# A change to a kernel

A Trainium2 kernel in raw Bass. Each change is traced through the code before it is run; then its result is given, and at the end why.

## The inputs

From the reference program:

~~~python
kernel_name = 'mk_adj_resnorm_d2_adj_r2_71ba31'
~~~

The reference program's inputs, by name, type and shape:

~~~text
x: float32 [128, 128, 128]
adj: float32 [128, 128]
L0_gnn_Wg0: float32 [128, 128]
L0_gnn_bg0: float32 [128]
L0_gnn_Wg1: float32 [128, 128]
L0_gnn_bg1: float32 [128]
L0_gnn_Wih: float32 [4, 512, 128]
L0_gnn_Whh: float32 [4, 512, 128]
L0_gnn_bih: float32 [4, 512]
L0_gnn_bhh: float32 [4, 512]
L1_gnn_W_lin: float32 [128, 128]
L1_gnn_W_val: float32 [128, 128]
L1_gnn_a: float32 [4, 32]
L1_gnn_W_out: float32 [128, 128]
L1_gnn_src: int32 [256]
L1_gnn_dst: int32 [256]
~~~

## The kernel

This version passes the check below. Parts that the changes do not touch are left out, as marked.

~~~python
from contextlib import ExitStack
import concourse.bass as bass
from concourse import mybir
from concourse.alu_op_type import AluOpType as ALU
F32 = mybir.dt.float32
F32R = mybir.dt.float32r
I32 = mybir.dt.int32
ACT = mybir.ActivationFunctionType
AX = mybir.AxisListType
P = 128
BANK = 512
SKIPS = 4
GATES = 4
# ... lines 14 to 16 left out
SLOPE = 0.2
FLT_MAX = 3.4028234e38
BT = 4
GNN_SLOTS = 4
def loop(engine, first, end):
    return engine.bass.Fori(first, end, engines=(engine.engine,), hint_back_edge=True)
class LstmPhase:
    def __init__(self, p, batches, pairs, n_batch, items_before, f_before):
        self.p, self.batches, self.pairs = p, batches, pairs
# ... lines 26 to 45 left out
    for p, batches, pairs in ((1, 4, 4), (2, 8, 2), (3, 8, 2), (4, 16, 2)):
# ... lines 47 to 49 left out
def front(nc, hT_hi, hT_lo, ident, adj_sb, psum, x, adj, Wg0, bg0, Wg1, bg1, Wih, Whh, bih, bhh):
# ... lines 51 to 55 left out
    with ExitStack() as ctx:
        def sb(name, shape, dt=F32):
            return ctx.enter_context(nc.sbuf_tensor(name, shape, dt))
        def sem(name):
            return ctx.enter_context(nc.semaphore(name))
# ... lines 61 to 63 left out
        ones = sb("ones", [P, 1])
# ... lines 65 to 72 left out
        bias = sb("bias", [P, SKIPS * GATES])
# ... lines 74 to 103 left out
        CREDIT = 2
        hi_bt = hT_hi[:, :].rearrange("p (b t) -> p b t", t=P)
        lo_bt = hT_lo[:, :].rearrange("p (b t) -> p b t", t=P)
        def windows_at(ph, view, it, tile, t):
            first = (it * (2 * ph.pairs) + tile) * ph.batches
# ... lines 109 to 141 left out
        def _(pe):
# ... lines 143 to 151 left out
            for p in range(SKIPS):
                pe.wait_ge(w_loaded[p % 2], 32 * (p // 2 + 1))
                for j in range(2):
                    if p >= 1:
                        pe.wait_ge(w_lo_ready, 2 * (p - 1) + j + 1)
                    for g in range(GATES):
                        mm = pe.transpose(psum[:, 4 + j, g * P:(g + 1) * P], w_raw[:, p % 2, j, g, :], ident[:, :])
# ... lines 159 to 163 left out
            with loop(pe, 0, gnn_iters) as it:
                for s in range(GNN_SLOTS):
                    pe.wait_ge(x_loaded[s], it * 16 + 16)
                    for b in range(BT):
                        mm = pe.matmul(psum[:, 2 * s, b * P:(b + 1) * P], x_tile[s][:, b, :], adjT[:, :], start=True, stop=True)
                    mm.then_inc(ax_psum, 1)
                for s in range(GNN_SLOTS):
# ... lines 171 to 174 left out
                    for b in range(BT):
                        mm = pe.matmul(out[:, b * P:(b + 1) * P], axT[s][:, b * P:(b + 1) * P], wg0[:, :], start=False,
                                       stop=(b == BT - 1), skip_group_check=True)
                    mm.then_inc(h1_psum, 1)
                for s in range(GNN_SLOTS):
                    pe.wait_ge(h1_ready, it * GNN_SLOTS + s + 1)
                    for b in range(BT):
                        mm = pe.matmul(psum[:, 2 * s, b * P:(b + 1) * P], h1[s][:, b, :], adjT[:, :], start=True, stop=True)
# ... lines 183 to 189 left out
            for ph in phases:
                with loop(pe, 0, ph.iters) as it:
                    for tile, t, k, forgets in ph.body():
# ... lines 193 to 200 left out
                        for g in order:
# ... lines 202 to 205 left out
                            mm = pe.matmul(out, wl, xh, start=False, stop=(t == 0))
# ... lines 207 to 219 left out
        def _(act):
# ... lines 221 to 225 left out
            with loop(act, 0, gnn_iters) as it:
# ... lines 227 to 229 left out
                for s in range(GNN_SLOTS):
                    act.wait_ge(ah_psum, it * GNN_SLOTS + s + 1)
                    act.activation(ahT[s], psum[:, 2 * s, :], ACT.Copy).then_inc(ahT_ready, 1)
                for s in range(GNN_SLOTS):
                    act.wait_ge(h2_psum, it * GNN_SLOTS + s + 1)
                    cols = bass.ds(it * (GNN_SLOTS * TW) + s * TW, TW)
                    act.activation(hT_hi[:, cols], psum[:, 2 * s + 1, :], ACT.Relu).then_inc(h2_hi, 1)
            act.wait_ge(b_ready, 1)
            act.wait_ge(h1_ready, tiles)
            for ph in phases:
                with loop(act, 0, ph.iters) as it:
# ... lines 241 to 245 left out
                    for tile, t, k, forgets in ph.body():
# ... lines 247 to 249 left out
                        for g in ((I, G, O) if t == 0 else (F, I, G, O)):
                            act.wait_ge(gate_psum[g], nf if g == F else n + 1)
                            if g == O:
                                act.wait_ge(h_mul, n + (CREDIT - 1))
# ... lines 254 to 270 left out
        def _(dve):
            dve.memset(ones[:, :], 1.0).then_inc(ones_ready, 1)
            dve.memset(start[:, 0:1], 0.0).then_inc(h2_done, GNN_SLOTS)
            dve.memset(start[:, 1:2], 0.0).then_inc(gates_read, CREDIT)
            dve.memset(start[:, 2:3], 0.0).then_inc(h_done, CREDIT)
            dve.memset(start[:, 3:4], 0.0).then_inc(h_mul, CREDIT)
# ... lines 277 to 279 left out
            dve.tensor_tensor(b_sum[:, :], b_raw[:, 0, :], b_raw[:, 1, :], ALU.add).then_inc(b_summed, 1)
# ... lines 281 to 285 left out
            dve.tensor_copy(bias[:, :], psum[:, 2, 0:SKIPS * GATES]).then_inc(b_ready, 1)
# ... lines 287 to 302 left out
            for ph in phases:
                with loop(dve, 0, ph.iters) as it:
                    def place(tile, t, k):
# ... lines 306 to 309 left out
                    def split(tile, t, k):
                        n = it * ph.per_iter + (ph.items_before + k)
                        hi, lo, full = place(tile, t, k)
                        dve.wait_ge(h_mul, n + (CREDIT + 1))
# ... lines 314 to 317 left out
                    for tile, t, k, forgets in ph.body():
# ... lines 319 to 322 left out
                        if t > 0:
                            dve.wait_ge(f_ready, nf)
                            dve.tensor_tensor(c, c, gate[s][F][:, 0:ph.width], ALU.mult).then_inc(fc_done, 1)
# ... lines 326 to 330 left out
                        else:
# ... lines 332 to 334 left out
                            dve.tensor_tensor(c, c, i_g, ALU.add).then_inc(c_ready, 1)
# ... lines 336 to 339 left out
                        dve.tensor_tensor(h_full[s][:, 0:ph.width], gate[s][O][:, 0:ph.width], tanh_c[s][:, 0:ph.width],
                                          ALU.mult).then_inc(h_mul, 1)
# ... lines 342 to 347 left out
def back(nc, hT_hi, hT_lo, ident, adj_sb, psum, x, W_lin, W_val, a, W_out, src, dst, out):
# ... lines 349 to 351 left out
    HEADS, DH = a.shape
    E = src.shape[0]
    EC = E // P
    GROUP = P // HEADS
    groups = B // GROUP
    pairs = GROUP // BT // 2
    GT = 2 * pairs
    KEPT = 2 * pairs + 1
    kept_from = [(1 + g * pairs) % KEPT for g in range(groups)]
# ... lines 361 to 365 left out
    with ExitStack() as ctx:
        def sb(name, shape, dt=F32):
            return ctx.enter_context(nc.sbuf_tensor(name, shape, dt))
        def sem(name):
            return ctx.enter_context(nc.semaphore(name))
        x1_kept = sb("x1_kept", [P, KEPT * 2 * BT, P])
        room = sb("room", [P, 2 * EC * TW + 2 * TW])
        space, taken = [x1_kept[:, :, :].rearrange("p b d -> p (b d)")], [0]
        def part(width):
            taken[0] += width
            return space[0][:, taken[0] - width:taken[0]]
        edge_row_i = part(2 * E).bitcast(I32).rearrange("p (j e) -> p j e", j=2)
        edge_col_i = sb("edge_col_i", [P, 2, EC], I32)
        edge_row = part(2 * E).rearrange("p (j e) -> p j e", j=2)
        edge_col = sb("edge_col", [P, EC, 2])
        count_i = part(E).bitcast(I32)
        count = part(E)
        index_i = sb("index_i", [P, EC], I32)
        index = sb("index", [P, EC])
        key_row = part(E)
        key_col = sb("key_col", [P, EC])
        less = part(E)
        rank = sb("rank", [P, EC])
        permute = part(EC * E).rearrange("p (c e) -> p c e", c=EC)
        spread = part(2 * EC * P).rearrange("p (j c n) -> p j c n", j=2, c=EC)
        sorted_row = part(2 * E).rearrange("p (j e) -> p j e", j=2)
# ... lines 392 to 421 stand in the diff
        moments = sb("moments", [P, 2, BT, 2])
        var_eps = sb("var_eps", [P, 2, BT])
        rstd = sb("rstd", [P, 2, BT])
        minus_mean = sb("minus_mean", [P, 2, BT])
        shift = sb("shift", [P, 2, BT])
        taken[0] = 0
# ... lines 428 to 458 stand in the diff
            with loop(engine, 0, pairs - 1) as j:
                yield j, False
            yield pairs - 1, last
        @block.sync
        def _(sp):
            for s in range(2):
                sp.dma_start(x_res[:, s], x[s * BT:(s + 1) * BT].rearrange("b t d -> t b d")).then_inc(x_loaded[s], 16)
            with loop(sp, 0, tiles // 2 - 1) as it:
                for s in range(2):
                    sp.wait_ge(S["y_done"], 2 * it + s + 1)
                    sp.dma_start(x_res[:, s], x[bass.ds((2 * it + 2 + s) * BT, BT)].rearrange("b t d -> t b d")).then_inc(x_loaded[s], 16)
        @block.gpsimd
        def _(pool):
            for j, e in enumerate((src, dst)):
                pool.dma_start(edge_row_i[:, j, :], e.rearrange("(a e) -> a e", a=1).broadcast_to([P, E])).then_inc(S["rows_loaded"], 16)
# ... lines 474 to 496 stand in the diff
                    cols = bass.ds((k + s) * TW, TW)
# ... lines 498 to 504 stand in the diff
                with loop(pool, 0, pairs - (phase == "edges" and g == groups - 1)) as j:
                    if phase == "edges":
# ... lines 507 to 521 stand in the diff
                for c in range(EC):
                    pe.matmul(psum[:, 2, j * E:(j + 1) * E], spread[:, j, c, :], permute[:, c, :], start=(c == 0), stop=(c == EC - 1))
            for r in range(EC):
                for c in range(EC):
                    mm = pe.matmul(psum[:, 3, 2 * r:2 * r + 2], permute[:, c, r * P:(r + 1) * P], edge_col[:, c, :],
                                   start=(c == 0), stop=(c == EC - 1))
            mm.then_inc(S["rows_psum"], 1)
            pe.wait_ge(S["onehots"], 2)
            for c in range(EC):
# ... lines 531 to 540 stand in the diff
                    mm = pe.transpose(psum[:, T_BANK + s, b * P:(b + 1) * P], hsum[:, s, b, :], ident[:, :])
                mm.then_inc(S["t_psum"], 1)
            def turn_x1(k, s):
                pe.wait_ge(S["x1_done"], k + 1)
                for b in range(BT):
                    mm = pe.transpose(psum[:, T_BANK + s, b * P:(b + 1) * P], y[:, s, b, :], ident[:, :])
                mm.then_inc(S["xt_psum"], 1)
            def project(k, s, h):
                pe.wait_ge(S["xT_ready"], k + 1)
                pe.wait_ge(S["xv_ready"], 2 * k + (h + 1))
                for b in range(2):
# ... lines 552 to 574 stand in the diff
                project(k, 0, 0)
# ... lines 576 to 603 stand in the diff
                    out_c = psum[:, VG_BANK + 2 * s + c, :]
                    to = to_r[:, c * P:(c + 1) * P]
                    pe.matmul(out_c, to, hi_t[:, bass.ds(k * BT, BT), :], start=True, stop=False)
                    mm = pe.matmul(out_c, to, lo_t[:, bass.ds(k * BT, BT), :], start=False, stop=True)
                mm.then_inc(S["vg_psum"], 1)
            def sum_by_source(k, s):
                pe.wait_ge(S["va_ready"], k + 1)
                for b in range(BT):
                    for c in range(EC):
                        mm = pe.matmul(psum[:, YT_BANK + s, b * P:(b + 1) * P], va[:, s, c, b * P:(b + 1) * P],
                                       from_node[:, c, :], start=(c == 0), stop=(c == EC - 1))
                mm.then_inc(S["yt_psum"], 1)
            def output(k, s):
                pe.wait_ge(S["yT_ready"], k + 1)
                pe.wait_ge(S["o_read"], k + 1)
                for b in range(BT):
                    mm = pe.matmul(psum[:, O_BANK + s, b * P:(b + 1) * P], yT[:, s, b * P:(b + 1) * P], w_outT[:, :],
                                   start=True, stop=True)
                mm.then_inc(S["o_psum"], 1)
            def mix_pair(g, j, last):
                k = tile_of(g, j, 0)
                for s in range(2):
                    sum_by_source(k + s, s)
                if not last:
                    for s in range(2):
                        value_gather(tile_of(g, j, 2 + s), j, s)
                for s in range(2):
                    output(k + s, s)
            for s in range(2):
                turn_h(s, s)
            for s in range(2):
                turn_x1(s, s)
            mixed = 0
# ... lines 637 to 662 stand in the diff
                    pe.wait_ge(S["xT_ready"], min(started * GT + 2, tiles))
                    pe.wait_ge(S["xv_ready"], 2 * started * GT + CREDIT)
                    pe.wait_ge(S["row_copied"], started)
                    for s in range(2):
                        value_gather(tile_of(g, 0, s), 0, s)
                    for j, last in steps(pe, True):
                        mix_pair(g, j, last)
                    mixed += 1
        @block.scalar
        def _(act):
            act.wait_ge(S["eps_done"], 1)
            act.activation(log_adj[:, :], adj_edge[:, :], ACT.Ln).then_inc(S["log_done"], 1)
            def half_bank(h):
# ... lines 676 to 687 stand in the diff
            def copy_yT(g, j):
                for s in range(2):
                    act.wait_ge(S["yt_psum"], tile_of(g, j, s) + 1)
                    act.activation(yT[:, s, :], psum[:, YT_BANK + s, :], ACT.Copy).then_inc(S["yT_ready"], 1)
            def normalize_and_store(g, j):
# ... lines 693 to 709 stand in the diff
                if phase == "edges":
                    if g > 0:
                        act.wait_ge(S["below_max"], g)
                        act.activation(row_d[:, :], row_c[:, :], ACT.Exp).then_inc(S["exp_done"], 1)
                    for j, last in steps(act, g == groups - 1):
# ... lines 715 to 731 stand in the diff
                else:
                    copy_yT(g, 0)
                    for j, last in steps(act, True):
                        if not last:
                            copy_yT(g, j + 1)
                        normalize_and_store(g, j)
            for s in range(2):
                act.wait_ge(stored[s], 16 * (tiles // 2))
        @block.vector
        def _(dve):
            dve.memset(ones[:, :], 1.0).then_inc(S["ones_done"], 1)
# ... lines 743 to 758 stand in the diff
            for j in range(2):
                dve.tensor_copy(edge_col[:, :, j], edge_col_i[:, j, :]).then_inc(S["ecol_done"], 1)
            dve.wait_ge(S["iota_done"], 2)
            dve.tensor_copy(count[:, :], count_i[:, :]).then_inc(S["tables_f"], 1)
            dve.tensor_copy(index[:, :], index_i[:, :]).then_inc(S["tables_f"], 1)
            dve.wait_ge(S["tables_f"], 3)
            dve.wait_ge(S["ecol_done"], 2)
            dve.scalar_tensor_tensor(out=key_row[:, :], in0=edge_row[:, 0, :], scalar=float(E), in1=count[:, :],
                                     op0=ALU.mult, op1=ALU.add).then_inc(S["key_done"], 1)
            dve.scalar_tensor_tensor(out=key_col[:, :], in0=edge_col[:, :, 0], scalar=float(E), in1=index[:, :],
                                     op0=ALU.mult, op1=ALU.add).then_inc(S["key_done"], 1)
            for c in range(EC):
                for j in range(2):
                    dve.tensor_scalar(spread[:, j, c, :], ones[:, :], edge_col[:, c, j:j + 1], None, ALU.mult).then_inc(S["spreads"], 1)
            dve.wait_ge(S["key_done"], 2)
            for c in range(EC):
                if c:
                    dve.wait_ge(S["ranks"], c)
                dve.tensor_scalar(less[:, :], key_row[:, :], key_col[:, c:c + 1], 0.0, ALU.is_lt, ALU.add,
# ... lines 778 to 782 left out
            dve.tensor_copy(sorted_row, psum[:, 2, :].rearrange("p (j e) -> p j e", j=2)).then_inc(S["rows_ready"], 1)
            dve.tensor_copy(sorted_col[:, :, :], psum[:, 3, 0:2 * EC].rearrange("p (c j) -> p c j", j=2)).then_inc(S["rows_ready"], 1)
            dve.memset(same_f[:, 0:1], 0.0)
            dve.memset(same_b[:, E - 1:E], 0.0).then_inc(S["rows_ready"], 1)
            dve.wait_ge(S["rows_ready"], 3)
            for j in range(2):
                dve.tensor_scalar(at_node[:, j, :], sorted_row[:, j, :], index[:, 0:1], None, ALU.is_equal).then_inc(S["onehots"], 1)
# ... lines 790 to 792 left out
            op.then_inc(S["onehots"], 1)
            dve.wait_ge(S["onehots"], 3)
            dve.tensor_copy(to_r[:, :], at_node[:, 1, :])
            dve.tensor_tensor(ends[:, :], at_node[:, 0, :], at_node[:, 1, :], ALU.add)
            dve.tensor_tensor(same_f[:, 1:E], sorted_row[:, 0, 1:E], sorted_row[:, 0, 0:E - 1], ALU.is_equal)
            dve.tensor_tensor(same_b[:, 0:E - 1], sorted_row[:, 0, 1:E], sorted_row[:, 0, 0:E - 1], ALU.is_equal).then_inc(S["sames"], 1)
            dve.wait_ge(S["sames"], 1)
            for same, cap in ((same_f, row_a), (same_b, row_b)):
                dve.tensor_scalar(cap[:, :], same[:, :], 2.0, -1.0, ALU.mult, ALU.add).then_inc(S["shifted"], 1)
            dve.wait_ge(S["shifted"], 2)
            for sign, cap in ((row_a, cap_f), (row_b, cap_b)):
                dve.tensor_scalar(cap[:, :], sign[:, :], FLT_MAX, None, ALU.mult).then_inc(S["caps"], 1)
            dve.wait_ge(S["adj_psum"], 1)
            for c in range(EC):
                if c:
                    dve.wait_ge(S["adj_done"], c)
                dve.tensor_tensor_reduce(less[:, 0:P], psum[:, 4, c * P:(c + 1) * P], to_node[:, c, :], 1.0, 0.0,
                                         ALU.mult, ALU.add, rank[:, c:c + 1]).then_inc(S["adj_done"], 1)
            dve.wait_ge(S["adj_done"], EC)
            dve.tensor_scalar(adj_edge[:, :], rank[:, :], LOG_EPS, None, ALU.add).then_inc(S["eps_done"], 1)
# ... lines 813 to 833 stand in the diff
                dve.wait_ge(S["x1_kept_ready"], k + 1)
                if mixed:
                    dve.wait_ge(stored[s], mixed * (16 * pairs))
                dve.tensor_tensor(y[:, s], psum[:, T_BANK + s, :].rearrange("p (b d) -> p b d", b=BT), x_res[:, s],
                                  ALU.add).then_inc(S["y_done"], 1)
# ... lines 839 to 854 stand in the diff
                dve.wait_ge(S["max_b"], g + 1)
                dve.tensor_tensor(row_c[:, :], rows[:, :], row_b[:, :], SUB).then_inc(S["below_max"], 1)
                dve.wait_ge(S["exp_done"], g + 1)
                dve.tensor_tensor_scan(row_a[:, :], same_f[:, :], row_d[:, :], 0.0, ALU.mult, ALU.add).then_inc(S["sum_f"], 1)
                dve.wait_ge(S["sum_f"], g + 1)
                dve.tensor_tensor_scan(row_b[:, ::-1], cap_b[:, ::-1], row_a[:, ::-1], 0.0, ALU.min, ALU.max).then_inc(S["sum_b"], 1)
                dve.wait_ge(S["sum_b"], g + 1)
                dve.reciprocal(row_c[:, :], row_b[:, :]).then_inc(S["recip_done"], 1)
                dve.wait_ge(S["recip_done"], g + 1)
# ... lines 864 to 870 stand in the diff
                for c in range(EC):
                    w = attn[:, c, bass.ds(j * (2 * BT * HEADS) + (2 * ahead + s) * BT * HEADS, BT * HEADS)]
                    op = dve.tensor_tensor(va[:, s, c, :].rearrange("p (r d) -> p r d", d=DH),
                                           psum[:, VG_BANK + 2 * s + c, :].rearrange("p (r d) -> p r d", d=DH),
                                           w.unsqueeze(2).broadcast_to([P, BT * HEADS, DH]), ALU.mult)
                op.then_inc(S["va_ready"], 1)
            def mix_pair(g, j, last):
# ... lines 878 to 894 stand in the diff
            for s in range(2):
                keep(s, s, x1_kept[:, kept_from[0] * 2 * BT + s * BT:kept_from[0] * 2 * BT + (s + 1) * BT, :])
            mixed = 0
            for phase, g in phases:
                if phase == "edges":
                    if g > 0:
                        softmax(g - 1)
# ... lines 902 to 923 stand in the diff
                        softmax(g)
                else:
                    if g == groups - 1:
                        attention_out(g)
                    for s in range(2):
                        weight_values(tile_of(g, 0, s), 0, s, 0)
                    for j, last in steps(dve, True):
                        mix_pair(g, j, last)
                    mixed += 1
def program(nc, x, adj, Wg0, bg0, Wg1, bg1, Wih, Whh, bih, bhh, W_lin, W_val, a, W_out, src, dst, out):
    B = x.shape[0]
    with ExitStack() as ctx:
        hT_hi = ctx.enter_context(nc.sbuf_tensor("hT_hi", [P, B * P], F32R))
        hT_lo = ctx.enter_context(nc.sbuf_tensor("hT_lo", [P, B * P], F32R))
        ident = ctx.enter_context(nc.sbuf_tensor("ident", [P, P], F32))
        adj_sb = ctx.enter_context(nc.sbuf_tensor("adj_sb", [P, P], F32))
        psum = ctx.enter_context(nc.psum_tensor("psum", [P, 8, BANK], F32))
        front(nc, hT_hi, hT_lo, ident, adj_sb, psum, x, adj, Wg0, bg0, Wg1, bg1, Wih, Whh, bih, bhh)
        back(nc, hT_hi, hT_lo, ident, adj_sb, psum, x, W_lin, W_val, a, W_out, src, dst, out)
# ... lines 943 to 957 left out
~~~

## The check

Each version is built for the chip and then run in the instruction-level simulator with its race detector on. The run must end, and the outputs must be finite and agree with the reference within bounds. A version can fail by a data race, a semaphore race, a deadlock, NaN or inf, wrong values, a read of memory that it has not written, or a refusal by the build. The simulator fills memory that was never written with NaN and refuses most reads of bytes that still belong to an earlier tile. The race detector takes semaphore waits and drains, with what follows from them, as order. Queue order serves between TensorE's matmuls and transposes, except in the row-tile case below; on another engine it does not order a compute instruction's write after an earlier compute instruction's read, whatever the distance. It also counts as data races, when nothing orders them, two engines on one PSUM bank and 32-partition quadrant, reads included; two matmuls from different row tiles of one tiling mode into one bank and quadrant; and two Pool instructions in which different Q7 cores both read or both write the same 16 partitions, the cores being counted from each operand's start partition. A wait on an engine's compute instruction covers its earlier compute instructions. Most reads of SBUF or PSUM bytes last written under another tensor's name are refused, padding included.

## Change 1, to the kernel above

~~~diff
--- before.py
+++ after.py
@@ -392,30 +392,33 @@
         sorted_col = sb("sorted_col", [P, EC, 2])
         at_node = part(2 * E).rearrange("p (j e) -> p j e", j=2)
         to_r = sb("to_r", [P, E], F32R)
-        ends = sb("ends", [P, E])
+        ends = sb("ends", [P, E], F32R)
         from_node = sb("from_node", [P, EC, P])
         to_node = part(EC * P).rearrange("p (c n) -> p c n", c=EC)
         adj_edge = sb("adj_edge", [P, EC])
         log_adj = sb("log_adj", [P, EC])
-        log_diag = sb("log_diag", [P, EC, P])
+        log_diag = part(EC * P).rearrange("p (c e) -> p c e", c=EC)
+        log_row = sb("log_row", [P, E])
         same_f, same_b = sb("same_f", [P, E]), part(E)
         cap_f, cap_b = sb("cap_f", [P, E]), sb("cap_b", [P, E])
         ones = sb("ones2", [P, P])
         minus_half = sb("minus_half", [P, BT])
         eps = sb("eps", [P, BT])
         zero = sb("zero", [P, BT])
-        start = sb("start2", [P, 8])
+        START = 12
+        start = sb("start2", [P, START])
         w_nat = part(3 * P).rearrange("p (j d) -> p j d", j=3)
         w_qv = sb("w_qv", [P, 2 * P])
         w_outT = sb("w_outT", [P, P])
-        a_diag = sb("a_diag", [P, HEADS])
-        a_relu = sb("a_relu", [P, HEADS])
-        a_lin = sb("a_lin", [P, HEADS])
-        w_lin_a = sb("w_lin_a", [P, HEADS])
+        PAIR_ROWS = 2 * BT * HEADS
+        A_COL = PAIR_ROWS - HEADS
+        a_wide = sb("a_wide", [P, A_COL + P])
         space[0], taken[0] = room, 0
         hsum = part(2 * TW).rearrange("p (s b t) -> p s b t", s=2, b=BT)
-        relu_z = part(4 * E).rearrange("p (h b e) -> p h b e", h=2, b=2)
-        xq = part(4 * P).rearrange("p (h b d) -> p h b d", h=2, b=2)
+        leaky = part(4 * E).rearrange("p (h b e) -> p h b e", h=2, b=2)
+        row_b, row_c, row_d = (part(E) for n in "bcd")
+        xq_hi = sb("xq_hi", [P, 2, 2, P], F32R)
+        xq_lo = sb("xq_lo", [P, 2, 2, P], F32R)
         x_res = sb("x_res", [P, 2, BT, P])
         y = sb("y", [P, 2, BT, P])
         stats = sb("stats", [P, 2, BT, 6])
@@ -428,31 +431,30 @@
         va = part(2 * EC * TW).rearrange("p (s c w) -> p s c w", s=2, c=EC)
         yT = part(2 * TW).rearrange("p (s w) -> p s w", s=2)
         x1T = sb("x1T", [P, 2, TW])
-        node_score = sb("node_score", [P, P])
-        row_a, row_b, row_c, row_d = (sb(f"row_{n}", [P, E]) for n in "abcd")
+        row_a = sb("row_a", [P, E])
         attn = sb("attn", [P, EC, P])
-        score = sb("score", [P, EC, P])
         rows = sb("rows", [P, E])
         names = ("ones_done rows_loaded cols_loaded w_loaded a_loaded iota_done a_zero tables_f ranks permutes spreads rows_psum "
-                 "rows_ready onehots adj_psum adj_done eps_done log_done diag_done sames shifted caps wT_psum wT_ready "
-                 "ab_done wa_psum wa_ready key_done ecol_done "
-                 "hsum_ready t_psum y_done stats_done moments_done var_done rstd_done x1_done x1_kept_ready xt_psum xT_ready "
-                 "qv_psum xq_ready xv_hi_ready xv_ready z_psum rz_ready edges_psum ns_ready score_psum score_ready "
-                 "rows_turned row_copied max_f max_b below_max exp_done sum_f sum_b recip_done attn_row attn_psum attn_ready "
+                 "rows_ready onehots adj_psum adj_done eps_done log_done diag_done log_psum log_ready sames shifted caps wT_psum wT_ready "
+                 "key_done ecol_done "
+                 "hsum_ready t_psum y_done stats_done moments_done var_done rstd_done shift_done x1_done x1_kept_ready xt_psum xT_ready "
+                 "qv_psum xq_ready hi_ready xv_ready z_psum leaky_ready edges_psum "
+                 "row_copied log_added max_f max_b below_max exp_done sum_f sum_b recip_done attn_row attn_psum attn_ready "
                  "vg_psum va_ready yt_psum yT_ready o_psum o_read stats2_done moments2_done var2_done rstd2_done shift2_done out_ready")
         S = {n: sem("b_" + n) for n in names.split()}
         x_loaded = [sem(f"b_x_loaded{s}") for s in range(2)]
         stored = [sem(f"b_stored{s}") for s in range(2)]
         CREDIT = 2
-        T_BANK, QV_BANK, Z_BANK, SCORE_BANK, ROW_BANK = 0, 2, 4, 6, 7
+        T_BANK, QV_BANK, Z_BANK, SCORE_BANK = 0, 2, 4, 6
         VG_BANK, YT_BANK, O_BANK = 0, 4, 6
-        NODE_COL = EC * P
+        ATTN_BANK = Z_BANK
         SUB = ALU.subtract
         block = ctx.enter_context(nc.Block())
         def bank2(b):
             return psum[:, b:b + 2, :]
         hi_t = hT_hi[:, :].rearrange("p (b d) -> p b d", d=P)
         lo_t = hT_lo[:, :].rearrange("p (b d) -> p b d", d=P)
+        score_banks = psum[:, SCORE_BANK:SCORE_BANK + 2, :].rearrange("p k c -> p (k c)")
         def tile_of(g, j, s):
             return g * GT + s + 2 * j
         def steps(engine, last):
@@ -474,23 +476,22 @@
                 pool.dma_start(edge_col_i[:, j, :], e.rearrange("(c p) -> p c", p=P), allow_slow_non_contiguous=True).then_inc(S["cols_loaded"], 16)
             for j, w in enumerate((W_lin, W_val, W_out)):
                 pool.dma_start(w_nat[:, j, :], w).then_inc(S["w_loaded"], 16)
-            pool.memset(a_diag[:, :], 0.0).then_inc(S["a_zero"], 1)
+            pool.memset(a_wide[:, :], 0.0).then_inc(S["a_zero"], 1)
             pool.iota(count_i[:, :], pattern=[[1, E]], base=0, channel_multiplier=0).then_inc(S["iota_done"], 1)
             pool.iota(index_i[:, :], pattern=[[P, EC]], base=0, channel_multiplier=1).then_inc(S["iota_done"], 1)
             pool.wait_ge(S["a_zero"], 1)
             for h in range(HEADS):
-                pool.dma_start(a_diag[h * DH:(h + 1) * DH, h:h + 1], a[h].rearrange("(d o) -> d o", o=1), allow_slow_non_contiguous=True).then_inc(S["a_loaded"], 16)
-            def rstd_of(s, ready, var_sem, done_sem, k, shifted=None):
+                pool.dma_start(a_wide[h * DH:(h + 1) * DH, A_COL + h:A_COL + h + 1], a[h].rearrange("(d o) -> d o", o=1), allow_slow_non_contiguous=True).then_inc(S["a_loaded"], 16)
+            def norm_factors(s, ready, var_sem, rstd_sem, shift_sem, k, credit=0):
                 pool.wait_ge(ready, k + 1)
-                if shifted:
-                    pool.wait_ge(S["out_ready"], k + (CREDIT - 1))
-                    pool.tensor_tensor(minus_mean[:, s, :], zero[:, :], moments[:, s, :, 0], SUB)
+                if credit:
+                    pool.wait_ge(S["out_ready"], k + (credit - 1))
+                pool.tensor_tensor(minus_mean[:, s, :], zero[:, :], moments[:, s, :, 0], SUB)
                 pool.tensor_tensor(var_eps[:, s, :], moments[:, s, :, 1], eps[:, :], ALU.add).then_inc(var_sem, 1)
                 pool.wait_ge(var_sem, k + 1)
-                pool.tensor_tensor(rstd[:, s, :], var_eps[:, s, :], minus_half[:, :], ALU.pow).then_inc(done_sem, 1)
-                if shifted:
-                    pool.wait_ge(done_sem, k + (CREDIT + 1))
-                    pool.tensor_tensor(shift[:, s, :], minus_mean[:, s, :], rstd[:, s, :], ALU.mult).then_inc(shifted, 1)
+                pool.tensor_tensor(rstd[:, s, :], var_eps[:, s, :], minus_half[:, :], ALU.pow).then_inc(rstd_sem, 1)
+                pool.wait_ge(rstd_sem, k + (credit + 1))
+                pool.tensor_tensor(shift[:, s, :], minus_mean[:, s, :], rstd[:, s, :], ALU.mult).then_inc(shift_sem, 1)
             def layer_norm_ahead(k):
                 for s in range(2):
                     pool.wait_ge(S["t_psum"], k + s + 1)
@@ -498,7 +499,7 @@
                     pool.tensor_tensor(hsum[:, s].rearrange("p b t -> p (b t)"), hT_hi[:, cols].bitcast(F32),
                                        hT_lo[:, cols].bitcast(F32), ALU.add).then_inc(S["hsum_ready"], 1)
                 for s in range(2):
-                    rstd_of(s, S["moments_done"], S["var_done"], S["rstd_done"], k + s)
+                    norm_factors(s, S["moments_done"], S["var_done"], S["rstd_done"], S["shift_done"], k + s)
             pool.wait_ge(S["diag_done"], EC)
             layer_norm_ahead(0)
             for phase, g in phases:
@@ -507,15 +508,13 @@
                         layer_norm_ahead(tile_of(g, j, 2))
                     else:
                         for s in range(2):
-                            rstd_of(s, S["moments2_done"], S["var2_done"], S["rstd2_done"], tile_of(g, j, s), S["shift2_done"])
+                            norm_factors(s, S["moments2_done"], S["var2_done"], S["rstd2_done"], S["shift2_done"], tile_of(g, j, s), CREDIT)
         @block.tensor
         def _(pe):
             pe.wait_ge(S["w_loaded"], 48)
             for j in range(3):
                 mm = pe.transpose(psum[:, 0, j * P:(j + 1) * P], w_nat[:, j, :], ident[:, :])
             mm.then_inc(S["wT_psum"], 1)
-            pe.wait_ge(S["ab_done"], 2)
-            pe.matmul(psum[:, 1, 0:HEADS], w_nat[:, 0, :], a_lin[:, :], start=True, stop=True).then_inc(S["wa_psum"], 1)
             pe.wait_ge(S["permutes"], EC)
             pe.wait_ge(S["spreads"], 2 * EC)
             for j in range(2):
@@ -531,10 +530,12 @@
                 mm = pe.matmul(psum[:, 4, c * P:(c + 1) * P], at_node[:, 0, c * P:(c + 1) * P], adj_sb[:, :], start=True, stop=True)
             mm.then_inc(S["adj_psum"], 1)
             pe.wait_ge(S["diag_done"], EC)
+            for c in range(EC):
+                mm = pe.matmul(psum[:, 5, c * P:(c + 1) * P], ones[:, :], log_diag[:, c, :], start=True, stop=True)
+            mm.then_inc(S["log_psum"], 1)
             pe.wait_ge(S["wT_ready"], 2)
-            pe.wait_ge(S["wa_ready"], 1)
-            pe.wait_ge(S["ab_done"], 2)
             pe.wait_ge(S["caps"], 2)
+            pe.wait_ge(S["log_ready"], 1)
             def turn_h(k, s):
                 pe.wait_ge(S["hsum_ready"], k + 1)
                 for b in range(BT):
@@ -552,23 +553,21 @@
                     mm = pe.matmul(psum[:, QV_BANK + h, b * 2 * P:(b + 1) * 2 * P], x1T[:, s, (2 * h + b) * P:(2 * h + b + 1) * P],
                                    w_qv[:, :], start=True, stop=True)
                 mm.then_inc(S["qv_psum"], 1)
-            def score_cols(j, s, b, base):
-                return psum[:, SCORE_BANK, bass.ds(j * (2 * BT * HEADS) + ((s * BT + b) * HEADS + base), HEADS)]
-            def node_scores(j, s):
-                for b in range(BT):
-                    pe.matmul(score_cols(j, s, b, NODE_COL), x1T[:, s, b * P:(b + 1) * P], w_lin_a[:, :],
-                              start=False, stop=True, skip_group_check=True)
             def gather(k, h):
                 pe.wait_ge(S["xq_ready"], 2 * k + (h + 1))
                 for b in range(2):
-                    mm = pe.matmul(psum[:, Z_BANK + h, b * E:(b + 1) * E], xq[:, h, b, :], ends[:, :], start=True, stop=True)
+                    z = psum[:, Z_BANK + h, b * E:(b + 1) * E]
+                    pe.matmul(z, xq_hi[:, h, b, :], ends[:, :], start=True, stop=False)
+                    mm = pe.matmul(z, xq_lo[:, h, b, :], ends[:, :], start=False, stop=True)
                 mm.then_inc(S["z_psum"], 1)
-            def edge_scores(k, j, s, h):
-                pe.wait_ge(S["rz_ready"], 2 * k + (h + 1))
+            def edge_scores(g, k, j, s, h):
+                pe.wait_ge(S["leaky_ready"], 2 * k + (h + 1))
+                if s == 0 and h == 0 and g > 0:
+                    pe.wait_ge(S["row_copied"], g)
                 for b in range(2):
-                    for c in range(EC):
-                        mm = pe.matmul(score_cols(j, s, 2 * h + b, c * P), relu_z[:, h, b, c * P:(c + 1) * P],
-                                       a_relu[:, :], start=False, stop=True, skip_group_check=True)
+                    n = s * BT + 2 * h + b
+                    mm = pe.matmul(score_banks[:, bass.ds(j * E, E)], a_wide[:, A_COL - n * HEADS:A_COL - n * HEADS + P],
+                                   leaky[:, h, b, :], start=(n == 0), stop=(n == 2 * BT - 1), skip_group_check=True)
                 return mm
             def edge_pair(g, j, last):
                 k, ahead = tile_of(g, j, 0), tile_of(g, j, 2)
@@ -576,28 +575,26 @@
                 project(k, 0, 1)
                 if not last:
                     turn_h(ahead, 0)
-                node_scores(j, 0)
                 gather(k, 0)
                 project(k + 1, 1, 0)
                 if not last:
                     turn_h(ahead + 1, 1)
                 gather(k, 1)
-                edge_scores(k, j, 0, 0)
+                edge_scores(g, k, j, 0, 0)
                 project(k + 1, 1, 1)
                 gather(k + 1, 0)
-                edge_scores(k, j, 0, 1)
-                node_scores(j, 1)
+                edge_scores(g, k, j, 0, 1)
                 gather(k + 1, 1)
-                edge_scores(k + 1, j, 1, 0)
+                edge_scores(g, k + 1, j, 1, 0)
                 if not last:
                     turn_x1(ahead, 0)
-                edge_scores(k + 1, j, 1, 1).then_inc(S["edges_psum"], 1)
+                edge_scores(g, k + 1, j, 1, 1).then_inc(S["edges_psum"], 1)
                 if not last:
                     turn_x1(ahead + 1, 1)
             def attention_by_edge(g):
                 pe.wait_ge(S["attn_row"], g + 1)
                 for c in range(EC):
-                    mm = pe.transpose(psum[:, ROW_BANK, c * P:(c + 1) * P], row_a[:, c * P:(c + 1) * P], ident[:, :])
+                    mm = pe.transpose(psum[:, ATTN_BANK, c * P:(c + 1) * P], row_a[:, c * P:(c + 1) * P], ident[:, :])
                 mm.then_inc(S["attn_psum"], 1)
             def value_gather(k, j, s):
                 for c in range(EC):
@@ -637,26 +634,13 @@
             for phase, g in phases:
                 if phase == "edges":
                     pe.wait_ge(S["o_read"], mixed * GT + CREDIT)
-                    for c in range(EC):
-                        pe.matmul(psum[:, SCORE_BANK, c * P:(c + 1) * P], log_diag[:, c, :], ones[:, :], start=(c == 0), stop=True,
-                                  skip_group_check=True)
                     for j, last in steps(pe, g == groups - 1):
                         edge_pair(g, j, last)
-                    pe.wait_ge(S["ns_ready"], g + 1)
-                    for c in range(EC):
-                        mm = pe.matmul(psum[:, SCORE_BANK, c * P:(c + 1) * P], ends[:, c * P:(c + 1) * P], node_score[:, :],
-                                       start=False, stop=True, skip_group_check=True)
-                    mm.then_inc(S["score_psum"], 1)
                     if g > 0:
                         attention_by_edge(g - 1)
                         pe.wait_ge(S["attn_ready"], g)
-                    pe.wait_ge(S["score_ready"], g + 1)
-                    for c in range(EC):
-                        mm = pe.transpose(psum[:, ROW_BANK, c * P:(c + 1) * P], score[:, c, :], ident[:, :])
-                    mm.then_inc(S["rows_turned"], 1)
                 else:
                     if g == groups - 1:
-                        pe.wait_ge(S["o_read"], mixed * GT + CREDIT)
                         attention_by_edge(g)
                         pe.wait_ge(S["attn_ready"], g + 1)
                     started = min(g + 2, groups)
@@ -676,12 +660,16 @@
                 return psum[:, QV_BANK + h, :].rearrange("p (b w) -> p b w", b=2)
             def query_and_value(k, h):
                 act.wait_ge(S["qv_psum"], 2 * k + (h + 1))
-                act.activation(xq[:, h], half_bank(h)[:, :, 0:P], ACT.Copy).then_inc(S["xq_ready"], 1)
-                act.activation(hi_t[:, bass.ds(k * BT + 2 * h, 2), :], half_bank(h)[:, :, P:2 * P], ACT.Copy).then_inc(S["xv_hi_ready"], 1)
-            def relu(k, h):
                 act.wait_ge(S["z_psum"], 2 * k + (h + 1))
-                act.activation(relu_z[:, h], psum[:, Z_BANK + h, :].rearrange("p (b e) -> p b e", b=2),
-                               ACT.Relu).then_inc(S["rz_ready"], 1)
+                act.activation(xq_hi[:, h], half_bank(h)[:, :, 0:P], ACT.Copy)
+                act.activation(hi_t[:, bass.ds(k * BT + 2 * h, 2), :], half_bank(h)[:, :, P:2 * P], ACT.Copy).then_inc(S["hi_ready"], 1)
+            def normalize(s, row_of, shift_sem, done_sem, n):
+                act.wait_ge(shift_sem, n + 1)
+                for b in range(BT):
+                    op = act.activation(row_of(b), row_of(b), ACT.Identity, bias=shift[:, s, b:b + 1], scale=rstd[:, s, b:b + 1])
+                op.then_inc(done_sem, 1)
+            def normalize_x1(k, s):
+                normalize(s, lambda b: y[:, s, b, :], S["shift_done"], S["x1_done"], k)
             def x1_turned(k, s):
                 act.wait_ge(S["xt_psum"], k + 1)
                 act.activation(x1T[:, s, :], psum[:, T_BANK + s, :], ACT.Copy).then_inc(S["xT_ready"], 1)
@@ -693,17 +681,16 @@
                 for s in range(2):
                     k = tile_of(g, j, s)
                     first = kept_from[g] * 2 * BT + s * BT
-                    act.wait_ge(S["shift2_done"], k + 1)
-                    for b in range(BT):
-                        row = x1_kept[:, bass.ds(j * (2 * BT) + (first + b), 1), :].rearrange("p o d -> p (o d)")
-                        op = act.activation(row, row, ACT.Identity, bias=shift[:, s, b:b + 1], scale=rstd[:, s, b:b + 1])
-                    op.then_inc(S["out_ready"], 1)
+                    normalize(s, lambda b: x1_kept[:, bass.ds(j * (2 * BT) + (first + b), 1), :].rearrange("p o d -> p (o d)"),
+                              S["shift2_done"], S["out_ready"], k)
                 for s in range(2):
                     k = tile_of(g, j, s)
                     first = kept_from[g] * 2 * BT + s * BT
                     act.wait_ge(S["out_ready"], k + (CREDIT + 1))
                     act.dma_start(out[bass.ds(k * BT, BT)].rearrange("b t d -> t b d"),
                                   x1_kept[:, bass.ds(j * (2 * BT) + first, BT), :]).then_inc(stored[s], 16)
+            for s in range(2):
+                normalize_x1(s, s)
             for s in range(2):
                 x1_turned(s, s)
             for phase, g in phases:
@@ -715,17 +702,19 @@
                         k = tile_of(g, j, 0)
                         query_and_value(k, 0)
                         query_and_value(k, 1)
-                        relu(k, 0)
                         query_and_value(k + 1, 0)
-                        relu(k, 1)
+                        if not last:
+                            normalize_x1(tile_of(g, j, 2), 0)
                         query_and_value(k + 1, 1)
-                        relu(k + 1, 0)
-                        relu(k + 1, 1)
+                        if not last:
+                            normalize_x1(tile_of(g, j, 3), 1)
                         if not last:
                             for s in range(2):
                                 x1_turned(tile_of(g, j, 2 + s), s)
-                    act.wait_ge(S["rows_turned"], g + 1)
-                    act.activation(rows[:, :], psum[:, ROW_BANK, 0:E], ACT.Copy).then_inc(S["row_copied"], 1)
+                    act.wait_ge(S["edges_psum"], (g + 1) * pairs)
+                    for j in range(pairs):
+                        op = act.activation(rows[j * PAIR_ROWS:(j + 1) * PAIR_ROWS, :], score_banks[0:PAIR_ROWS, j * E:(j + 1) * E], ACT.Copy)
+                    op.then_inc(S["row_copied"], 1)
                     if g == groups - 1:
                         act.wait_ge(S["below_max"], g + 1)
                         act.activation(row_d[:, :], row_c[:, :], ACT.Exp).then_inc(S["exp_done"], 1)
@@ -743,16 +732,11 @@
             dve.memset(minus_half[:, :], -0.5).then_inc(S["ones_done"], 1)
             dve.memset(eps[:, :], LN_EPS).then_inc(S["ones_done"], 1)
             dve.memset(zero[:, :], 0.0).then_inc(S["ones_done"], 1)
-            for n, freed in enumerate((S["t_psum"], S["x1_kept_ready"], S["xv_ready"], S["o_read"], S["out_ready"], S["rstd2_done"])):
+            for n, freed in enumerate((S["t_psum"], S["x1_kept_ready"], S["xv_ready"], S["o_read"], S["out_ready"], S["rstd2_done"], S["z_psum"])):
                 dve.memset(start[:, n:n + 1], 0.0).then_inc(freed, CREDIT)
-            dve.wait_ge(S["a_loaded"], 16 * HEADS)
-            dve.tensor_scalar(a_lin[:, :], a_diag[:, :], SLOPE, None, ALU.mult).then_inc(S["ab_done"], 1)
-            dve.tensor_scalar(a_relu[:, :], a_diag[:, :], 1.0 - SLOPE, None, ALU.mult).then_inc(S["ab_done"], 1)
             dve.wait_ge(S["wT_psum"], 1)
             dve.tensor_copy(w_qv[:, :], psum[:, 0, 0:2 * P]).then_inc(S["wT_ready"], 1)
             dve.tensor_copy(w_outT[:, :], psum[:, 0, 2 * P:3 * P]).then_inc(S["wT_ready"], 1)
-            dve.wait_ge(S["wa_psum"], 1)
-            dve.tensor_copy(w_lin_a[:, :], psum[:, 1, 0:HEADS]).then_inc(S["wa_ready"], 1)
             dve.wait_ge(S["rows_loaded"], 32)
             dve.tensor_copy(edge_row, edge_row_i).then_inc(S["tables_f"], 1)
             dve.wait_ge(S["cols_loaded"], 32)
@@ -813,21 +797,17 @@
             dve.wait_ge(S["log_done"], 1)
             for c in range(EC):
                 dve.tensor_scalar(log_diag[:, c, :], ident[:, :], log_adj[:, c:c + 1], None, ALU.mult).then_inc(S["diag_done"], 1)
+            dve.wait_ge(S["log_psum"], 1)
+            dve.tensor_copy(log_row[:, :], psum[:, 5, 0:E]).then_inc(S["log_ready"], 1)
             def moments_of(s, tile_rows, st_sem, mo_sem, n):
                 for b in range(BT):
                     op = dve.bn_stats(stats[:, s, b, :], tile_rows(b))
                 op.then_inc(st_sem, 1)
                 dve.wait_ge(st_sem, n + 1)
-                dve.memset(start[:, 7:8], 0.0)
+                dve.memset(start[:, START - 1:START], 0.0)
                 for b in range(BT):
                     op = dve.bn_aggr(moments[:, s, b, :], stats[:, s, b, :])
                 op.then_inc(mo_sem, 1)
-            def normalize(s, rstd_sem, n):
-                dve.wait_ge(rstd_sem, n + 1)
-                for b in range(BT):
-                    op = dve.tensor_scalar(y[:, s, b, :], y[:, s, b, :], moments[:, s, b, 0:1], rstd[:, s, b:b + 1],
-                                           SUB, ALU.mult)
-                return op
             def residual_and_moments(k, s, mixed, x_count):
                 dve.wait_ge(S["t_psum"], k + (CREDIT + 1))
                 dve.wait_ge(x_loaded[s], x_count)
@@ -839,16 +819,24 @@
                 dve.wait_ge(S["y_done"], k + 1)
                 moments_of(s, lambda b: y[:, s, b, :], S["stats_done"], S["moments_done"], k)
             def keep(k, s, place):
-                normalize(s, S["rstd_done"], k).then_inc(S["x1_done"], 1)
                 dve.wait_ge(S["x1_done"], k + 1)
                 dve.tensor_copy(place, y[:, s]).then_inc(S["x1_kept_ready"], 1)
-            def value_lo(k, h):
-                dve.wait_ge(S["xv_hi_ready"], 2 * k + (h + 1))
+            def query_and_value_lo(k, h):
+                dve.wait_ge(S["hi_ready"], 2 * k + (h + 1))
+                dve.tensor_tensor(xq_lo[:, h], psum[:, QV_BANK + h, :].rearrange("p (b w) -> p b w", b=2)[:, :, 0:P],
+                                  xq_hi[:, h].bitcast(F32), SUB).then_inc(S["xq_ready"], 1)
                 cols = bass.ds(k * BT + 2 * h, 2)
                 dve.tensor_tensor(lo_t[:, cols, :], psum[:, QV_BANK + h, :].rearrange("p (b w) -> p b w", b=2)[:, :, P:2 * P],
                                   hi_t[:, cols, :].bitcast(F32), SUB).then_inc(S["xv_ready"], 1)
+            def leaky_relu(k, h):
+                dve.wait_ge(S["z_psum"], 2 * k + (h + (CREDIT + 1)))
+                z = psum[:, Z_BANK + h, :].rearrange("p (b e) -> p b e", b=2)
+                dve.scalar_tensor_tensor(out=leaky[:, h], in0=z, scalar=SLOPE, in1=z, op0=ALU.mult,
+                                         op1=ALU.max).then_inc(S["leaky_ready"], 1)
             def softmax(g):
                 dve.wait_ge(S["row_copied"], g + 1)
+                dve.tensor_tensor(rows[:, :], rows[:, :], log_row[:, :], ALU.add).then_inc(S["log_added"], 1)
+                dve.wait_ge(S["log_added"], g + 1)
                 dve.tensor_tensor_scan(row_a[:, :], cap_f[:, :], rows[:, :], -FLT_MAX, ALU.min, ALU.max).then_inc(S["max_f"], 1)
                 dve.wait_ge(S["max_f"], g + 1)
                 dve.tensor_tensor_scan(row_b[:, ::-1], cap_b[:, ::-1], row_a[:, ::-1], -FLT_MAX, ALU.min, ALU.max).then_inc(S["max_b"], 1)
@@ -864,7 +852,7 @@
                 dve.tensor_tensor(row_a[:, :], row_d[:, :], row_c[:, :], ALU.mult).then_inc(S["attn_row"], 1)
             def attention_out(g):
                 dve.wait_ge(S["attn_psum"], g + 1)
-                dve.tensor_copy(attn[:, :, :], psum[:, ROW_BANK, 0:EC * P].rearrange("p (c r) -> p c r", c=EC)).then_inc(S["attn_ready"], 1)
+                dve.tensor_copy(attn[:, :, :], psum[:, ATTN_BANK, 0:EC * P].rearrange("p (c r) -> p c r", c=EC)).then_inc(S["attn_ready"], 1)
                 dve.wait_ge(S["attn_ready"], g + 1)
             def weight_values(k, j, s, ahead):
                 dve.wait_ge(S["vg_psum"], k + 1)
@@ -878,17 +866,19 @@
                 if not last:
                     for s in range(2):
                         weight_values(tile_of(g, j, 2 + s), j, s, 1)
+                first = [kept_from[g] * 2 * BT + s * BT for s in range(2)]
                 for s in range(2):
                     k = tile_of(g, j, s)
+                    place = x1_kept[:, bass.ds(j * (2 * BT) + first[s], BT), :]
                     dve.wait_ge(S["o_psum"], k + 1)
-                    first = kept_from[g] * 2 * BT + s * BT
-                    place = x1_kept[:, bass.ds(j * (2 * BT) + first, BT), :]
                     dve.tensor_tensor(place, psum[:, O_BANK + s, :].rearrange("p (b d) -> p b d", b=BT), place,
                                       ALU.add).then_inc(S["o_read"], 1)
+                for s in range(2):
+                    k = tile_of(g, j, s)
                     dve.wait_ge(S["rstd2_done"], k + (CREDIT - 1))
                     dve.wait_ge(S["o_read"], k + (CREDIT + 1))
-                    dve.memset(start[:, 7:8], 0.0)
-                    moments_of(s, lambda b: x1_kept[:, bass.ds(j * (2 * BT) + (first + b), 1), :].rearrange("p o d -> p (o d)"),
+                    dve.memset(start[:, START - 2:START - 1], 0.0)
+                    moments_of(s, lambda b: x1_kept[:, bass.ds(j * (2 * BT) + (first[s] + b), 1), :].rearrange("p o d -> p (o d)"),
                                S["stats2_done"], S["moments2_done"], k)
             for s in range(2):
                 residual_and_moments(s, s, 0, 16)
@@ -902,22 +892,24 @@
                     for j, last in steps(dve, g == groups - 1):
                         k, ahead = tile_of(g, j, 0), tile_of(g, j, 2)
                         over = isinstance(j, int)
-                        for s in range(2):
-                            value_lo(k + s, 0)
-                            if s == 0:
-                                value_lo(k + s, 1)
-                            if not last:
-                                residual_and_moments(ahead + s, s, mixed, (j + 1) * 16 + (g * pairs * 16 + 16))
                         if not last:
                             at = kept_from[g + 1] * 2 * BT if over else j * (2 * BT) + (kept_from[g] + 1) * 2 * BT
+                        query_and_value_lo(k, 0)
+                        query_and_value_lo(k, 1)
+                        leaky_relu(k, 0)
+                        if not last:
+                            residual_and_moments(ahead, 0, mixed, (j + 1) * 16 + (g * pairs * 16 + 16))
+                        query_and_value_lo(k + 1, 0)
+                        leaky_relu(k, 1)
+                        if not last:
+                            residual_and_moments(ahead + 1, 1, mixed, (j + 1) * 16 + (g * pairs * 16 + 16))
+                        query_and_value_lo(k + 1, 1)
+                        leaky_relu(k + 1, 0)
+                        if not last:
                             keep(ahead, 0, x1_kept[:, bass.ds(at, BT), :])
-                        value_lo(k + 1, 1)
+                        leaky_relu(k + 1, 1)
                         if not last:
                             keep(ahead + 1, 1, x1_kept[:, bass.ds(at + BT, BT), :])
-                    dve.wait_ge(S["edges_psum"], (g + 1) * pairs)
-                    dve.tensor_copy(node_score[:, :], psum[:, SCORE_BANK, NODE_COL:NODE_COL + P]).then_inc(S["ns_ready"], 1)
-                    dve.wait_ge(S["score_psum"], g + 1)
-                    dve.tensor_copy(score[:, :, :], psum[:, SCORE_BANK, 0:EC * P].rearrange("p (c r) -> p c r", c=EC)).then_inc(S["score_ready"], 1)
                     if g > 0:
                         attention_out(g - 1)
                     if g == groups - 1:
~~~

### Trace

1. The diff, in order.
- Declarations: `ends` becomes F32R; `log_diag` moves into `x1_kept`; new `log_row`, `a_wide`, `leaky`, `xq_hi`/`xq_lo`; `row_b/c/d` move into `room`; `start` has 12 columns; `a_diag`, `a_relu`, `a_lin`, `w_lin_a`, `score` and `node_score` go.
- Semaphores: `log_psum`, `log_ready`, `shift_done`, `hi_ready`, `leaky_ready`, `log_added` are new; `ab_done` and others go. `SCORE_BANK` is read as banks 6 and 7; attention moves to bank 4.
- Pool: memset and DMAs target `a_wide`; `norm_factors` makes shift for both norms.
- TensorE: log matmul in bank 5; hi/lo gather; `edge_scores` reads `a_wide` and `leaky`; node scores and score transposes go.
- ScalarE: hi copies, first normalization, `rows` copies by 32-partition blocks.
- VectorE: `a_loaded` wait and scaled copies go; adds `query_and_value_lo`, `leaky_relu`, log add; the mix loop is split.

2. Space. `"p (b e) -> p b e", b=2` over a 512-column bank gives E=256, EC=2. Two score banks hold 1024 columns, so four pairs fit, consistent with HEADS=4, PAIR_ROWS=32, KEPT=9. `x1_kept` then has 9·8·128=9216 columns; the parts add up to 5248 with `log_diag` at 4352–4608. In `room`: hsum 1024, leaky 1024, rows 768, total 2816 of 3072. Both fit.

3. Is `log_diag` overwritten before TensorE reads it? VectorE executes `dve.wait_ge(S["log_psum"], 1)` before any `keep`, so the kept rows come later. `log_row` is written under its own name before `softmax` reads it. Closed.

4. `row_b/c/d` occupy columns 2048–2816, which `yT` also uses. VectorE writes `row_b` in an edges phase after waiting `o_psum` for the earlier mix, and so after TensorE's reads of yT. ScalarE writes yT only after `yt_psum`, which follows `va_ready` from VectorE after its softmax. Ordered both ways.

5. The xq ring. With two credits in `z_psum`, n=2k+h waits for n+1. For n=0 and 1 the memset alone meets the wait, because the first gather follows xq_ready, which follows hi_ready. For n=2 the value 3 means gather 0 is done, so `xq_hi[:,0]` is free. `xq_lo` is written after `hi_ready`, which follows the same wait. TensorE waits `xq_ready` n+1. No race here.

6. Z banks and `leaky`. gather(k+1,0) is issued after edge_scores(k,0,0), which waited `leaky_ready` 1, so bank 4 has been read. leaky n=2 waits `z_psum` ≥ 5, the third gather, which lies behind edge_scores n=0 on TensorE, so `leaky[:,0]` is free. The last trip has the same order without the ahead calls.

7. Deadlock? Middle trip: project 0 and 1, turn_h, gather 0 need VectorE lo 0 only. Project 2 needs lo 0. ScalarE q2 needs gather 0. VectorE residual needs turn_h, already issued. ScalarE `normalize_x1` needs Pool shift from those moments, and q3 follows. leaky 2 needs gather 2, which needs lo 2. `keep(ahead)` needs x1_done, issued before. Every wait points to something issued; no cycle.

8. Pool factors. `minus_mean` of k is rewritten after the shift of k−2: that shift met ScalarE's `shift_done` wait, x1_done met VectorE's `keep`, and moments k came after. In mix, `out_ready` ≥ k+1 with two credits covers k−2. After a mix, `stored[s]` is waited before y and moments are rewritten. Closed.

9. Scores. Rows n·4+h come from `a_wide` slices at 28−4n, n=0…7, offset 28 down to 0. start at n=0 clears the bits of the whole bank and leaves the data, and pairs run one after another, so the finished neighbour in the bank keeps its values. Reuse in group g>0 waits `row_copied` ≥ g. ScalarE waits `edges_psum` ≥ 4(g+1) before copying.

10. `leaky_relu` has `in0=z` and `in1=z`, both in PSUM. The Trainium skill, page "PSUM — Partial Sum Buffer", states that a VectorE instruction takes at most one PSUM tensor input, and that a second is read as zeros without an error. That would give max(0.2z, 0). It is a fault in values, or a refusal if the builder checks it; the printed lines do not show such a check.

11. Who orders the load of `a_wide` before TensorE reads it? The writes are `pool.memset(a_wide[:, :], 0.0)`, then four DMAs into `a_wide[h * DH:(h + 1) * DH, ...]`, each `.then_inc(S["a_loaded"], 16)`. The only waiter was `dve.wait_ge(S["a_loaded"], 16 * HEADS)`, which the diff deletes together with `ab_done`, on which TensorE waited twice.
The replacement matmul reads `a_wide[:, A_COL - n * HEADS:...]` after `leaky_ready`, `row_copied` and earlier waits. Is there another path? TensorE waits `w_loaded` 48, but those are other DMAs, issued before the ones into `a_wide`; the Trainium skill, page "DMA: Bandwidth & Descriptors", says completion is not FIFO per issuing engine and that only the full count shows landing. Pool waits `a_zero` before issuing, which orders the memset and not the DMA's end. Pool's later `diag_done` wait likewise says nothing about the transfer.
The left-out VectorE lines 778–782 sit inside the rank and permutation block; no printed line supplies the wait. So `a_loaded` reaches 64 with nobody waiting, and the DMA writes are unordered with the first `edge_scores`.

12. Operand checks: gather has F32R on both sides, with `ends` finished before `caps`, which TensorE waits on. The log matmul pairs F32 `ones` with F32 `log_diag`. No fault in either.

13. Forecast: the unordered DMA write and TensorE read of `a_wide` exist on every schedule, even if the transfer lands long before, and should be reported as a data race. The double PSUM input is a second fault; it would come first only if the build rejects it.

Verdict before the run: it fails with a data race (chance of passing: 4 in 100).

### Result

The version was refused by the build.

~~~text
AssertionError: scalar_tensor_tensor: in0 and in1 cannot both be in PSUM; an instruction reads at most one non-scalar input from PSUM (copy one to SBUF first)
  line 934, in program: back(nc, hT_hi, hT_lo, ident, adj_sb, psum, x, W_lin, W_val, a, W_out, src, dst, out)
  line 729, in back: @block.vector
  line 899, in _: leaky_relu(k, 0)
  line 834, in leaky_relu: dve.scalar_tensor_tensor(out=leaky[:, h], in0=z, scalar=SLOPE, in1=z, op0=ALU.mult,
~~~

## Trying a fix

Step 10 found it: line 834 of the message passes `z`, a view of bank `Z_BANK + h`, as both `in0` and `in1` of `leaky_relu`, reached from line 899. Step 11 found a second fault, the deleted `a_loaded` wait; TensorE, the reader of `a_wide`, regains it.

~~~diff
--- before.py
+++ after.py
@@ -439,5 +439,5 @@
                  "key_done ecol_done "
                  "hsum_ready t_psum y_done stats_done moments_done var_done rstd_done shift_done x1_done x1_kept_ready xt_psum xT_ready "
-                 "qv_psum xq_ready hi_ready xv_ready z_psum leaky_ready edges_psum "
+                 "qv_psum xq_ready hi_ready xv_ready z_psum z_copied leaky_ready edges_psum "
                  "row_copied log_added max_f max_b below_max exp_done sum_f sum_b recip_done attn_row attn_psum attn_ready "
                  "vg_psum va_ready yt_psum yT_ready o_psum o_read stats2_done moments2_done var2_done rstd2_done shift2_done out_ready")
@@ -537,4 +537,5 @@
             pe.wait_ge(S["caps"], 2)
             pe.wait_ge(S["log_ready"], 1)
+            pe.wait_ge(S["a_loaded"], 16 * HEADS)
             def turn_h(k, s):
                 pe.wait_ge(S["hsum_ready"], k + 1)
@@ -832,5 +833,7 @@
                 dve.wait_ge(S["z_psum"], 2 * k + (h + (CREDIT + 1)))
                 z = psum[:, Z_BANK + h, :].rearrange("p (b e) -> p b e", b=2)
-                dve.scalar_tensor_tensor(out=leaky[:, h], in0=z, scalar=SLOPE, in1=z, op0=ALU.mult,
+                dve.tensor_copy(leaky[:, h], z).then_inc(S["z_copied"], 1)
+                dve.wait_ge(S["z_copied"], 2 * k + (h + 1))
+                dve.scalar_tensor_tensor(out=leaky[:, h], in0=z, scalar=SLOPE, in1=leaky[:, h], op0=ALU.mult,
                                          op1=ALU.max).then_inc(S["leaky_ready"], 1)
             def softmax(g):
~~~

The copy leaves one PSUM input and still gives max(0.2z, z). `z_copied` rises once per half, in the order of the calls, so its wait meets its own copy. The buffer is free by the existing `z_psum` wait, and `leaky_ready` still follows the last read of the bank. `a_loaded` reaches 64 without needing TensorE. One semaphore is added where the change removed more than it added. A further fault hidden by the refusal is the remaining risk. Chance of passing: 82 in 100.

The patched version passed the check.

The run confirms that both repairs together satisfy the check; neither was run alone, so the need for the `a_loaded` wait is not proven, and the patched version was not run on a chip. The patch cures the fault at the cost of one more VectorE instruction per half. "TensorE ... regains it" is inexact: `dve.wait_ge(S["a_loaded"], 16 * HEADS)` was VectorE's, reaching TensorE through `ab_done`. ScalarE could make the SBUF operand instead.

## Why change 1 failed

A VectorE instruction may take at most one tensor input from PSUM, and two views of the same bytes count as two; the Trainium skill's page "PSUM — Partial Sum Buffer" gives this limit. Before the change, ScalarE's `relu` had one PSUM input and no VectorE instruction read the gathered values in the Z banks. The scaled copies `a_lin` and `a_relu` waited for `a_loaded`, and `ab_done` carried that order to TensorE.

On a chip. The build refuses this version, so no program exists and nothing reaches a chip.

The trace in hindsight. Step 10 found the operands and cited the limit, but left open whether the build would refuse them, because "the printed lines do not show such a check". The final step consequently ranked the race first, although each version is built before it is simulated, so a build refusal precedes any simulated race. The printed `in0=z` and `in1=z` with that rule were enough to forecast a failure either way: a build refusal if the builder enforces the limit, and wrong values if it does not. Only the refusal is sure to come before the race.

Step 11's second fault was not run: the failing version never reached the race detector. Its reading stands on the printed code, where no other waiter appears; the left-out lines were not seen. The patched version does not have the fault: `pe.wait_ge(S["a_loaded"], 16 * HEADS)`, which is 64 with four heads, stands ahead of the first `edge_scores`.

To carry over. When a change gives a VectorE instruction two tensor inputs, check the memory of each; pointer scalars do not count. Two PSUM inputs, even the same view twice, break the operand limit, and a build refusal ranks ahead of any race found in the same version.
